# A change to a kernel

A Trainium2 kernel in raw Bass. Each change is traced through the code before it is run; then its result is given, and at the end why.

## The inputs

From the reference program:

~~~python
kernel_name = 'mk_metaformer_d1_conv_nchw512_r4_9ae4a3'
~~~

The reference program's inputs, by name, type and shape:

~~~text
x: float32 [16, 128, 48, 48]
L0_conv_norm_w: float32 [128]
L0_conv_norm_b: float32 [128]
L0_conv_fc1_w: float32 [128, 8]
L0_conv_fc1_b: float32 [8]
L0_conv_fc2_w: float32 [8, 128]
L0_conv_fc2_b: float32 [128]
L0_conv_Win: float32 [4, 32, 64]
L0_conv_conv_w: float32 [4, 32, 1, 3, 3]
L0_conv_conv_b: float32 [4, 32]
L0_conv_Wx: float32 [4, 10, 32]
L0_conv_Wdt: float32 [4, 32, 8]
L0_conv_dt_bias: float32 [4, 32]
L0_conv_A_log: float32 [4, 32, 1]
L0_conv_Dp: float32 [4, 32]
L0_conv_onorm_w: float32 [4, 32]
L0_conv_onorm_b: float32 [4, 32]
L0_conv_Wout: float32 [4, 32, 32]
L0_conv_proj_w: float32 [128, 128]
L0_conv_proj_b: float32 [128]
L0_conv_skip_scale: float32 [1]
L0_ffn_gate_weight: float32 [128, 16]
L0_ffn_w1: float32 [16, 128, 128]
L0_ffn_b1: float32 [16, 128]
L0_ffn_w2: float32 [16, 128, 128]
L0_ffn_b2: float32 [16, 128]
~~~

## The kernel

This version passes the check below. Parts that the changes do not touch are left out, as marked.

~~~python
from contextlib import ExitStack
import concourse.bass as bass
from concourse import mybir
ALU = mybir.AluOpType
ACT = mybir.ActivationFunctionType
AX_X = mybir.AxisListType.X
F32 = mybir.dt.float32
F32R = mybir.dt.float32r
U32 = mybir.dt.uint32
B, C, HH, WW = 16, 128, 48, 48
L = HH * WW
KD = 4
DC = C // KD
E, DFF = 16, 128
CAP = L // E * 2
R1 = C // 16
TH = 3
TL = L // TH
CH = TL // 2
CR = CH // WW
PW = WW + 2
PL = (HH + 2) * PW
SL = HH * PW
QL = L // 4
QH = QL // 2
NT = 6
TT = QL // NT
BG = 128 // E
SOFTPLUS_MAX = 40.0
MATS = ["J128", "CEN128", "CEN32", "J32", "IDENT", "WZ", "WXT", "WDTT", "WB", "WCC", "WOUT", "PROJ", "FC2"]
VECS = ["norm_w", "norm_b", "conv_b", "dt_bias", "A_log", "Dp", "onorm_w", "onorm_b", "proj_b", "fc1_b", "fc2_b",
        "skip", "eps_in", "eps_ln"]
def build_program(nc, x, mats, vecs, fc1, gate, winx, convw, w1, b1, w2, b2, out):
    x2_dram = nc.dram_tensor("x2_dram", (B, C, L), F32).ap()
    xf_parts = [nc.dram_tensor(f"xf_{n}", (B, C, L), F32).ap() for n in ("high", "low")]
    aff_dram = nc.dram_tensor("aff_dram", (B, E, L), F32).ap()
    gates_dram = nc.dram_tensor("gates_dram", (B, E, L), F32).ap()
    gate_parts = [nc.dram_tensor(f"gates_{n}", (B, E, L), F32).ap() for n in ("high", "low")]
    with ExitStack() as keep:
        def sb(name, shape, dt=F32):
            return keep.enter_context(nc.sbuf_tensor(name, shape, dt))
        psum = keep.enter_context(nc.psum_tensor("psum", [128, 8, 512], F32))
        route = Route(sb, keep.enter_context(nc.semaphore("search0")))
        mixer_phase(nc, psum, route, x, mats, vecs, fc1, gate, winx, convw, x2_dram, xf_parts, aff_dram, gates_dram, gate_parts)
        expert_phase(nc, psum, route, w1, w2, b1, b2, x2_dram, xf_parts, aff_dram, gates_dram, gate_parts, out)
def wait(eng, semaphore, value):
    if not isinstance(value, int) or value > 0:
        eng.wait_ge(semaphore, value)
def slot(psum, s):
    return psum[:, 2 * s:2 * s + 2, 0:CH]
def third(t):
    return slice(t * TL, (t + 1) * TL)
def halves(ap):
    return ap.rearrange("p (a n) -> p a n", a=2)
def done(b, t=TH - 1):
    return b * TH + (t + 1)
def in_order(k, image, c):
    if k % 2:
        image = image[:, ::-1, ::-1]
    if k >= 2:
        image = image.rearrange("p h w -> p w h")
    return image[:, c * CR:(c + 1) * CR, :]
class Route:
    BITS = 30
    STEP, INIT = 5, 2
    def __init__(self, sb, steps):
        self.steps = steps
        self.A = sb("affinities", [128, L])
        self.thr, self.cand, self.take, self.bit = (sb(n, [128, 1], U32) for n in ("thr", "cand", "take", "bit"))
        self.cnt = sb("cnt", [128, 1])
    def init(self, v, step):
        v.memset(self.thr[:], 0).then_inc(step, 1)
        v.memset(self.bit[:], 2 ** (self.BITS - 1)).then_inc(step, 1)
    def search(self, v, step, n, reached):
        base = n * self.STEP + self.INIT
        v.wait_ge(step, base)
        v.tensor_tensor(self.cand[:], self.thr[:], self.bit[:], ALU.bitwise_or).then_inc(step, 1)
        v.wait_ge(step, base + 1)
        v.tensor_scalar(reached, self.A[:], self.cand[:].bitcast(F32), 0.0, ALU.is_ge, ALU.add,
                        accum_out=self.cnt[:]).then_inc(step, 1)
        v.wait_ge(step, base + 2)
        v.tensor_scalar(self.take[:], self.cnt[:], float(CAP), self.bit[:], ALU.is_ge, ALU.mult).then_inc(step, 1)
        v.wait_ge(step, base + 3)
        v.tensor_tensor(self.thr[:], self.thr[:], self.take[:], ALU.bitwise_or).then_inc(step, 1)
        v.tensor_scalar(self.bit[:], self.bit[:], 1, None, ALU.logical_shift_right).then_inc(step, 1)
    def gates(self, v, step, stages, W, Q, gated):
        A, cnt, t = self.A[:], self.cnt[:], self.thr[:].bitcast(F32)
        n = self.INIT + self.BITS * self.STEP
        for stage in stages:
            if stage == 0:
                v.wait_ge(step, n)
                v.tensor_scalar(W, A, t, 0.0, ALU.is_gt, ALU.add, accum_out=cnt).then_inc(step, 1)
            elif stage == 1:
                v.wait_ge(step, n + 1)
                v.tensor_scalar(cnt, cnt, -1.0, float(CAP), ALU.mult, ALU.add).then_inc(step, 1)
                v.tensor_scalar(Q, A, t, None, ALU.is_equal).then_inc(step, 1)
            elif stage == 2:
                v.wait_ge(step, n + 3)
                v.tensor_tensor_scan(W, Q, Q, 0.0, ALU.add, ALU.max).then_inc(step, 1)
            elif stage == 3:
                v.wait_ge(step, n + 4)
                v.scalar_tensor_tensor(Q, W, cnt, Q, ALU.is_le, ALU.mult).then_inc(step, 1)
            elif stage == 4:
                v.wait_ge(step, n + 5)
                v.scalar_tensor_tensor(Q, A, t, Q, ALU.is_gt, ALU.add).then_inc(step, 1)
            elif stage == 5:
                v.wait_ge(step, n + 6)
# ... lines 108 to 111 left out
            else:
                v.wait_ge(step, n + 8)
                v.tensor_tensor(self.A[:].bitcast(F32R), W, Q, ALU.subtract).then_inc(gated, 1)
    def store_gates(self, sp, group, W, Q, gates_dram, gate_parts, stored):
        images = slice(group * BG, (group + 1) * BG)
        for dst, src in ((gates_dram, W), (gate_parts[0], Q), (gate_parts[1], self.A[:])):
            sp.dma_start(dst[images].rearrange("b e n -> (b e) n"), src).then_inc(stored, 16)
def mixer_phase(nc, psum, route, x, mats, vecs, fc1, gate, winx, convw, x2_dram, xf_parts, aff_dram, gates_dram,
                gate_parts):
    SEARCH_FROM = 10
    PER = route.BITS // (B - 1 - SEARCH_FROM)
    with ExitStack() as ctx:
        def sb(name, shape):
            return ctx.enter_context(nc.sbuf_tensor(name, shape, F32))
        def sem(name):
            return ctx.enter_context(nc.semaphore(name))
        m_all = sb("m_all", [128, len(MATS), 128])
        M = {n: m_all[:, i, :] for i, n in enumerate(MATS)}
        v_all = sb("v_all", [128, len(VECS)])
        V = {n: v_all[:, i:i + 1] for i, n in enumerate(VECS)}
# ... lines 132 to 141 left out
        X = [sb(f"X{i}", [128, L]) for i in range(2)]
        XS = [sb(f"XS{i}", [128, PL]) for i in range(2)]
        zsum = [sb(f"zsum{i}", [128, TH]) for i in range(2)]
        stack = sb("stack", [96, KD, SL])
        SQ = sb("SQ", [128, L])
        RS = sb("RS", [128, L])
        U = sb("U", [128, L])
        ZS = sb("ZS", [128, L])
        CLXM = sb("CLXM", [128, L])
        DH = sb("DH", [128, L])
        DA = sb("DA", [128, L])
        DU = sb("DU", [128, L])
        G = sb("G", [128, L])
        XF = G
        XF_HIGH, XF_LOW = (buf[:].bitcast(F32R) for buf in (ZS, DU))
        X2 = sb("X2", [128, L])
        se1 = sb("se1", [R1, 1])
        sex = sb("sex", [128, 1])
        s1 = sb("s1", [128, 3])
        LGT = sb("LGT", [128, QL])
# ... lines 162 to 164 left out
        names = ("consts a_loaded gates_ready gates_stored border_zero prep_exp prep_vec prep_mm prep_done x_loaded stacked x2_stored high_stored low_stored aff_stored "
# ... lines 166 to 168 left out
                 "yc_pe sq2 var2_pe ln2 rstd2 yn g "
                 "out_pe xm cen3_pe sq3 var3_pe ln3 rstd3 proj_pe pr x2 "
                 "cen4_pe sq4 var4_pe ln4 rstd4 xf xf_high xf_low "
                 "skipped dpu_pool dpu lg_pe lg_copy lgt_pe lg_max lg_sub lg_exp lg_sum lg_rec aff_ready afft_pe afft").split()
        S = {n: sem("m_" + n) for n in names}
        search = route.steps
        def run(eng, front, mid, tail, gate_of_last=None, begin_search=None):
            def pair(b0, searching, ends=False):
                for par in range(2):
                    b = b0 + par
                    last = ends and par == 1
                    mid(b, par, searching)
                    if not last:
                        front(b + 1, 1 - par)
                    tail(b, par, last, searching)
            front(0, 0)
            pair(0, False)
            if begin_search:
                with eng.Fori(1, SEARCH_FROM // 2) as i:
                    pair(i * 2, False)
                begin_search()
            with eng.Fori(SEARCH_FROM // 2 if begin_search else 1, B // 2 - 1) as i:
                pair(i * 2, True)
            pair(B - 2, True, ends=True)
            if gate_of_last:
                gate_of_last()
        def after_first(b):
            return not (isinstance(b, int) and b == 0)
        block = ctx.enter_context(nc.Block())
        @block.sync
        def _(sp):
            for dst, src in ((m_all[:], mats), (v_all[:], vecs), (fc1s[:], fc1), (gates[:, 0:E], gate),
                             (winxs[:], winx), (convws[:], convw)):
                sp.dma_start(dst, src).then_inc(S["consts"], 16)
            def load(b, par):
                sp.dma_start(X[par][:], x[b]).then_inc(S["x_loaded"], 16)
            def front(b, par):
                wait(sp, S["xs"], done(b))
                wait(sp, S["conv_pe"], b * TH)
                for j in range(3):
                    for k in range(KD):
                        sp.dma_start(stack[DC * j:DC * j + DC, k, :],
                                     XS[par][DC * k:DC * k + DC, j * PW:j * PW + SL]).then_inc(S["stacked"], 16)
            def mid(b, par, searching):
                if not (isinstance(b, int) and b == B - 1):
                    wait(sp, S["x2"], b * TH)
                    load(b + 1, 1 - par)
                if after_first(b):
                    store_affinities(b)
            def tail(b, par, last, searching):
                wait(sp, S["x2"], done(b))
                sp.dma_start(x2_dram[b], X2[:]).then_inc(S["x2_stored"], 16)
                wait(sp, S["xf_high"], done(b))
                sp.dma_start(xf_parts[0][b], ZS[:]).then_inc(S["high_stored"], 16)
                wait(sp, S["xf_low"], done(b))
                sp.dma_start(xf_parts[1][b], DU[:]).then_inc(S["low_stored"], 16)
            def store_affinities(b):
                wait(sp, S["afft"], b)
                for j in range(4):
                    sp.dma_start(aff_dram[b - 1, :, j * QL:(j + 1) * QL],
                                 LGT[32 * j:32 * j + E, :]).then_inc(S["aff_stored"], 16)
            def begin_search():
                wait(sp, S["aff_stored"], 64 * (SEARCH_FROM - 1))
                sp.dma_start(route.A[:], aff_dram[0:BG].rearrange("b e n -> (b e) n")).then_inc(S["a_loaded"], 16)
            load(0, 0)
            def gate_of_last():
                wait(sp, S["gates_ready"], 1)
                route.store_gates(sp, 0, XS[B % 2][:, 0:L], X[B % 2][:], gates_dram, gate_parts, S["gates_stored"])
                store_affinities(B)
            run(sp, front, mid, tail, gate_of_last, begin_search)
            for s in ("x2_stored", "high_stored", "low_stored"):
                wait(sp, S[s], 16 * B)
            wait(sp, S["aff_stored"], 64 * B)
            wait(sp, S["gates_stored"], 16 * 3)
        @block.gpsimd
        def _(pool):
            for i in range(2):
                nc.gpsimd.memset(XS[i][:], 0.0).then_inc(S["border_zero"], 1)
            nc.gpsimd.memset(aff[:], 0.0).then_inc(S["border_zero"], 1)
            nc.gpsimd.memset(gates[:, E:32], 0.0).then_inc(S["border_zero"], 1)
            def front(b, par):
                pass
            def mid(b, par, searching):
                wait(pool, S["low_stored"], b * 16)
                for t in range(TH):
                    wait(pool, S["delta"], done(b, t))
                    wait(pool, S["u"], done(b, t))
                    nc.gpsimd.tensor_tensor(DU[:, third(t)], DH[:, third(t)], U[:, third(t)],
                                            ALU.mult).then_inc(S["du_pool"], 1)
                for t in range(TH - 1):
                    wait(pool, S["hc"], done(b, t))
                    wait(pool, S["skipped"], b * (TH - 1) + (t + 1))
                    nc.gpsimd.tensor_tensor(DU[:, third(t)], DU[:, third(t)], CLXM[:, third(t)],
                                            ALU.add).then_inc(S["dpu_pool"], 1)
            def tail(b, par, last, searching):
                wait(pool, S["yc_pe"], done(b))
                for t in range(TH):
                    wait(pool, S["xf"], done(b, t))
                    wait(pool, S["xf_high"], done(b, t))
                    nc.gpsimd.tensor_tensor(XF_LOW[:, third(t)], XF[:, third(t)], ZS[:, third(t)],
                                            ALU.subtract).then_inc(S["xf_low"], 1)
            run(pool, front, mid, tail)
        @block.scalar
        def _(act):
            def rstd(ln, ps, b, t, out_sem, eps, scale=1.0):
                nc.scalar.activation(halves(RS[:, third(t)]), slot(psum, ps), ACT.Ln, bias=V[eps],
                                     scale=scale).then_inc(S[ln], 1)
                wait(act, S[ln], done(b, t))
                nc.scalar.activation(RS[:, third(t)], RS[:, third(t)], ACT.Exp, scale=-0.5).then_inc(S[out_sem], 1)
# ... lines 278 to 282 left out
            def norm(squares, rstds):
                squares(0)
                squares(1)
                rstds(0)
                squares(2)
                rstds(1)
                rstds(2)
            def front(b, par):
                def squares(t):
                    wait(act, S["cen1_pe"], done(b, t))
                    if after_first(b):
                        wait(act, S["var2_pe"], done(b - 1, t))
                    nc.scalar.activation(halves(SQ[:, third(t)]), slot(psum, 1 + t), ACT.Square).then_inc(S["sq1"], 1)
                def rstds(t):
                    wait(act, S["var1_pe"], done(b, t))
                    if after_first(b):
                        wait(act, S["yn"], done(b - 1, t))
                    rstd("ln1", 0, b, t, "rstd1", "eps_in", 1.0 + 1e-5)
# ... lines 301 to 306 left out
            def copy_logits(b):
                wait(act, S["lg_pe"], b)
                wait(act, S["aff_stored"], (b - 1) * 64)
                nc.scalar.activation(LGT[:].rearrange("p (a n) -> p a n", a=2), psum[:, 4:6, 0:QH],
                                     ACT.Copy).then_inc(S["lg_copy"], 1)
            def exp_logits(b):
                wait(act, S["lg_sub"], b)
                nc.scalar.activation(lg[:], lg[:], ACT.Exp).then_inc(S["lg_exp"], 1)
            def copy_affinities(b):
                wait(act, S["afft_pe"], b)
                nc.scalar.activation(LGT[:].rearrange("p (a n) -> p a n", a=2), psum[:, 4:6, 0:QH],
                                     ACT.Copy).then_inc(S["afft"], 1)
            def mid(b, par, searching):
# ... lines 320 to 338 left out
                def decay(t):
                    wait(act, S["delta"], done(b, t))
                    nc.scalar.activation(DA[:, third(t)], DH[:, third(t)], ACT.Exp, scale=a_neg).then_inc(S["decay"], 1)
                def skipped(t):
                    nc.scalar.activation(CLXM[:, third(t)], U[:, third(t)], ACT.Copy, scale=V["Dp"]).then_inc(S["skipped"], 1)
# ... lines 344 to 358 left out
                def squares(t):
                    if t == 1 and after_first(b):
                        copy_affinities(b)
                    wait(act, S["yc_pe"], done(b, t))
                    nc.scalar.activation(halves(SQ[:, third(t)]), slot(psum, 1 + t), ACT.Square).then_inc(S["sq2"], 1)
                def rstds(t):
                    wait(act, S["var2_pe"], done(b, t))
                    rstd("ln2", 0, b, t, "rstd2", "eps_ln")
                norm(squares, rstds)
            def tail(b, par, last, searching):
                for t in range(TH):
                    wait(act, S["cen3_pe"], done(b, t))
                    wait(act, *((S["var2_pe"], done(b, t)) if last else (S["var1_pe"], done(b + 1, t))))
                    nc.scalar.activation(halves(SQ[:, third(t)]), slot(psum, t), ACT.Square).then_inc(S["sq3"], 1)
                for t in range(TH):
                    wait(act, S["var3_pe"], done(b, t))
                    wait(act, *((S["yn"], done(b, t)) if last else (S["xn"], done(b + 1, t))))
                    rstd("ln3", (3, 0, 1)[t], b, t, "rstd3", "eps_ln")
                def squares(t):
                    wait(act, S["cen4_pe"], done(b, t))
                    wait(act, S["var3_pe"], done(b, t))
                    nc.scalar.activation(halves(SQ[:, third(t)]), slot(psum, 1 + t), ACT.Square).then_inc(S["sq4"], 1)
                def rstds(t):
                    wait(act, S["var4_pe"], done(b, t))
                    wait(act, S["pr"], done(b, t))
                    rstd("ln4", 0, b, t, "rstd4", "eps_ln")
# ... lines 385 to 389 left out
            def gate_of_last():
                copy_logits(B)
                exp_logits(B)
                copy_affinities(B)
            run(act, front, mid, tail, gate_of_last)
        @block.vector
        def _(dve):
            v = nc.vector
            wait(dve, S["consts"], 16 * 6)
            for dx in range(3):
                v.tensor_tensor(wconv[:, :, dx, :], winxs[:], convws[:, :, dx, :], ALU.mult).then_inc(S["prep_vec"], 1)
            v.tensor_scalar(projw[:], M["PROJ"], V["norm_w"], None, ALU.mult).then_inc(S["prep_vec"], 1)
            v.tensor_scalar(fc2_neg, V["fc2_b"], -1.0, None, ALU.mult).then_inc(S["prep_vec"], 1)
            wait(dve, S["prep_exp"], 1)
            v.tensor_scalar(a_neg, a_exp, -1.0, None, ALU.mult).then_inc(S["prep_vec"], 1)
            wait(dve, S["prep_mm"], 3)
            v.tensor_copy(wdelta[:], psum[:, 0, 0:128]).then_inc(S["prep_done"], 1)
            v.tensor_copy(projc[:], psum[:, 2, 0:128]).then_inc(S["prep_done"], 1)
            v.tensor_tensor(proj_c, psum[:, 4, 0:1], V["proj_b"], ALU.add).then_inc(S["prep_done"], 1)
            wait(dve, S["prep_vec"], 6)
            wait(dve, S["prep_done"], 3)
            wait(dve, S["border_zero"], 4)
            def interior(par, t):
                return XS[par][:].rearrange("p (h w) -> p h w", w=PW)[:, 1 + 16 * t:17 + 16 * t, 1:1 + WW]
            def rows(ap):
                return ap.rearrange("p (a h w) -> p a h w", a=2, w=WW)
            def ps_rows(s):
                return slot(psum, s).rearrange("p a (h w) -> p a h w", w=WW)
            def front(b, par):
                for t in range(TH):
                    wait(dve, S["rstd1"], done(b, t))
                    v.scalar_tensor_tensor(interior(par, t).rearrange("p (a h) w -> p a h w", a=2), ps_rows(1 + t),
                                           V["norm_w"], rows(RS[:, third(t)]), ALU.mult, ALU.mult).then_inc(S["xn"], 1)
            def mid(b, par, searching):
# ... lines 424 to 426 left out
                for t in range(TH):
                    wait(dve, S["pre_pe"], done(b, t))
                    v.tensor_scalar(halves(CLXM[:, third(t)]), slot(psum, (3, 0, 1)[t]), V["dt_bias"], SOFTPLUS_MAX,
                                    ALU.add, ALU.min).then_inc(S["clamped"], 1)
                if after_first(b):
                    shift_logits(b)
                wait(dve, S["yc_pe"], b * TH)
                def delta(t):
                    wait(dve, S["sp_ln"], done(b, t))
                    v.scalar_tensor_tensor(halves(DH[:, third(t)]), slot(psum, (3, 0, 1)[t]), V["dt_bias"],
                                           halves(CLXM[:, third(t)]), ALU.add, ALU.max).then_inc(S["delta"], 1)
                def dbu(t):
                    wait(dve, S["bc_pe"], done(b, t))
                    wait(dve, S["du_pool"], done(b, t))
                    v.tensor_tensor(halves(DU[:, third(t)]), halves(DU[:, third(t)]), slot(psum, (3, 0, 1)[t]),
                                    ALU.mult).then_inc(S["dbu"], 1)
                def scan(t):
                    wait(dve, S["decay"], done(b, t))
                    wait(dve, S["dbu"], done(b, t))
                    if t:
                        wait(dve, S["h"], done(b, t - 1))
                    v.tensor_tensor_scan(DH[:, third(t)], DA[:, third(t)], DU[:, third(t)],
                                         DH[:, t * TL - 1:t * TL] if t else 0.0, ALU.mult, ALU.add).then_inc(S["h"], 1)
                def hc(t):
                    wait(dve, S["cc_pe"], done(b, t))
                    wait(dve, S["h"], done(b, t))
                    v.tensor_tensor(halves(DU[:, third(t)]), halves(DH[:, third(t)]), slot(psum, (2, 3, 0)[t]),
                                    ALU.mult).then_inc(S["hc"], 1)
# ... lines 455 to 469 left out
                v.scalar_tensor_tensor(DU[:, third(TH - 1)], U[:, third(TH - 1)], V["Dp"], DU[:, third(TH - 1)],
                                       ALU.mult, ALU.add).then_inc(S["dpu"], 1)
                wait(dve, S["sex_exp"], b + 1)
                wait(dve, S["xm"], b * TH)
                v.tensor_scalar(s1[:, 0:1], sex[:], 1.0, None, ALU.add).then_inc(S["se_add"], 1)
                wait(dve, S["se_add"], b * 2 + 1)
                v.reciprocal(s1[:, 1:2], s1[:, 0:1]).then_inc(S["se_add"], 1)
# ... lines 477 to 480 left out
                for t in range(TH):
# ... lines 482 to 486 left out
                    v.scalar_tensor_tensor(G[:, third(t)], G[:, third(t)], V["onorm_b"], ZS[:, third(t)],
                                           ALU.add, ALU.mult).then_inc(S["g"], 1)
                if searching:
                    find_gates(b, par, range(3, 4))
            def tail(b, par, last, searching):
# ... lines 492 to 500 left out
                for t in range(TH):
# ... lines 502 to 506 left out
                    v.scalar_tensor_tensor(X2[:, third(t)], X2[:, third(t)], proj_c, X[par][:, third(t)],
                                           ALU.add, ALU.add).then_inc(S["x2"], 1)
                if searching:
                    find_gates(b, par, range(5, PER + 2 * (isinstance(b, int) and b == B - 1)))
                wait(dve, S["out_pe"], done(b))
                for t in range(TH):
                    wait(dve, S["rstd4"], done(b, t))
                    v.tensor_tensor(halves(XF[:, third(t)]), slot(psum, 1 + t), halves(RS[:, third(t)]),
                                    ALU.mult).then_inc(S["xf"], 1)
            def banks(ap):
                return ap.rearrange("p (a i) j -> p a (i j)", a=2)
            def shift_logits(b):
                wait(dve, S["lgt_pe"], b)
                lp = psum[0:TT, 4:6, 0:NT // 2 * 128].rearrange("p a (g e) -> p a g e", e=32)[:, :, :, 0:E]
                v.tensor_reduce(banks(lgst[:, 0]), lp, AX_X, ALU.max).then_inc(S["lg_max"], 1)
                wait(dve, S["lg_max"], b)
                v.tensor_tensor(lg[:].rearrange("p (a i) j e -> p a (i j) e", a=2), lp,
                                banks(lgst[:, 0]).unsqueeze(3).to_broadcast([TT, 2, NT * 2, E]),
                                ALU.subtract).then_inc(S["lg_sub"], 1)
            def affinities(b):
                wait(dve, S["lg_exp"], b)
                v.tensor_reduce(lgst[:, 1], lg[:], AX_X, ALU.add).then_inc(S["lg_sum"], 1)
                wait(dve, S["lg_sum"], b)
                v.reciprocal(lgst[:, 2], lgst[:, 1]).then_inc(S["lg_rec"], 1)
                wait(dve, S["lg_rec"], b)
                wait(dve, S["afft_pe"], b - 1)
                v.tensor_tensor(aff[:, :, :, 0:E], lg[:], lgst[:, 2].unsqueeze(3).to_broadcast([TT, NT, 4, E]),
                                ALU.mult).then_inc(S["aff_ready"], 1)
            def begin_search():
                route.init(v, search)
                wait(dve, S["a_loaded"], 16)
            def find_gates(b, par, stages):
                if isinstance(b, int) and b == B - 1:
                    route.gates(v, search, stages, XS[1 - par][:, 0:L], X[1 - par][:], S["gates_ready"])
                else:
                    for n in stages:
                        route.search(v, search, (b - SEARCH_FROM) * PER + n, DA[:])
            def gate_of_last():
                shift_logits(B)
                affinities(B)
            run(dve, front, mid, tail, gate_of_last, begin_search)
        @block.tensor
        def _(pe):
            mm = nc.tensor.matmul
            def full(s, w, src, t):
                for a in range(2):
                    last = mm(psum[:, 2 * s + a, 0:CH], w, src[:, t * TL + a * CH:t * TL + (a + 1) * CH],
                              start=True, stop=True)
                return last
# ... lines 556 to 562 left out
            def norm(centre, variance):
                centre(0)
                centre(1)
                variance(0)
                centre(2)
                variance(1)
                variance(2)
            def front(b, par):
                wait(pe, S["x_loaded"], b * 16 + 16)
                def centre(t):
                    if after_first(b):
                        wait(pe, S["yn"], done(b - 1, t))
                    full(1 + t, M["CEN128"], X[par], t).then_inc(S["cen1_pe"], 1)
                def variance(t):
                    wait(pe, S["sq1"], done(b, t))
                    if t:
                        wait(pe, S["ln1"], done(b, t - 1))
                    elif after_first(b):
                        wait(pe, S["ln2"], done(b - 1))
                    full(0, M["J128"], SQ, t).then_inc(S["var1_pe"], 1)
                norm(centre, variance)
            def logits(b):
                wait(pe, S["xf"], b * TH)
                for a in range(2):
                    for j in range(4):
                        at = j * QL + a * QH
                        last = mm(psum[32 * j:32 * j + 32, 4 + a, 0:QH], gates[:], XF[:, at:at + QH], start=True, stop=True)
                last.then_inc(S["lg_pe"], 1)
            def transpose_logits(b):
                wait(pe, S["lg_copy"], b)
                for n in range(NT):
                    bank, col = 4 + n // 3, n % 3 * 128
                    last = nc.tensor.transpose(psum[0:TT, bank, col:col + 128], LGT[:, n * TT:(n + 1) * TT], M["IDENT"])
                last.then_inc(S["lgt_pe"], 1)
            def transpose_affinities(b):
                wait(pe, S["aff_ready"], b)
                for n in range(NT):
                    bank, col = 4 + n // 3, n % 3 * TT
                    last = nc.tensor.transpose(psum[:, bank, col:col + TT], aff[:, n].rearrange("p j e -> p (j e)"),
                                               M["IDENT"][0:TT, 0:TT])
                last.then_inc(S["afft_pe"], 1)
            def mid(b, par, searching):
# ... lines 605 to 641 left out
                def spread_b(t):
                    wait(pe, S["delta"], done(b, t))
                    full((3, 0, 1)[t], M["WB"], U, t).then_inc(S["bc_pe"], 1)
                def spread_c(t):
                    if t == 0:
                        wait(pe, S["sex_exp"], b + 1)
                    else:
                        wait(pe, S["dbu"], done(b, t - 1))
                    full((2, 3, 0)[t], M["WCC"], U, t).then_inc(S["cc_pe"], 1)
# ... lines 651 to 658 left out
                def centre(t):
                    if t == 0:
                        wait(pe, S["dbu"], done(b))
                    if t == 1 and after_first(b):
                        transpose_affinities(b)
                        wait(pe, S["afft"], b)
                    if t < TH - 1:
                        wait(pe, S["dpu_pool"], b * (TH - 1) + (t + 1))
                    else:
                        wait(pe, S["dpu"], b + 1)
                    full(1 + t, M["CEN32"], DU, t).then_inc(S["yc_pe"], 1)
                def variance(t):
                    wait(pe, S["sq2"], done(b, t))
                    if t == 0:
                        wait(pe, S["hc"], done(b))
                    else:
                        wait(pe, S["ln2"], done(b, t - 1))
                    full(0, M["J32"], SQ, t).then_inc(S["var2_pe"], 1)
                norm(centre, variance)
            def tail(b, par, last_image, searching):
                wait(pe, S["g"], done(b))
                for t in range(TH):
                    wait(pe, *((S["yn"], done(b, t)) if last_image else (S["xn"], done(b + 1, t))))
                    for a in range(2):
                        for k in range(KD):
                            seq = G[:].rearrange("p (h w) -> p h w", w=WW)
                            last = mm(psum[32 * k:32 * k + 32, 2 * (1 + t) + a, 0:CH], M["WOUT"][:, 32 * k:32 * k + 32],
                                      in_order(k, seq, 2 * t + a), start=True, stop=True)
                    last.then_inc(S["out_pe"], 1)
                wait(pe, *((S["ln2"], done(b)) if last_image else (S["ln1"], done(b + 1))))
                for t in range(TH):
                    wait(pe, S["xm"], done(b, t))
                    full(t, M["CEN128"], CLXM, t).then_inc(S["cen3_pe"], 1)
                for t in range(TH):
                    wait(pe, S["sq3"], done(b, t))
                    full((3, 0, 1)[t], M["J128"], SQ, t).then_inc(S["var3_pe"], 1)
                for t in range(TH):
                    if t:
                        wait(pe, S["ln3"], done(b, t - 1))
                    full((2, 3, 0)[t], projc[:], CLXM, t).then_inc(S["proj_pe"], 1)
                def centre(t):
                    if t == 0:
                        wait(pe, S["ln3"], done(b))
                    wait(pe, S["x2"], done(b, t))
                    full(1 + t, M["CEN128"], X2, t).then_inc(S["cen4_pe"], 1)
                def variance(t):
                    wait(pe, S["sq4"], done(b, t))
                    if t == 0:
                        wait(pe, S["pr"], done(b))
                    else:
                        wait(pe, S["ln4"], done(b, t - 1))
                    full(0, M["J128"], SQ, t).then_inc(S["var4_pe"], 1)
                norm(centre, variance)
            def gate_of_last():
                logits(B)
                transpose_logits(B)
                wait(pe, S["lg_sub"], B)
                transpose_affinities(B)
            run(pe, front, mid, tail, gate_of_last)
def expert_phase(nc, psum, route, w1, w2, b1, b2, x2_dram, xf_parts, aff_dram, gates_dram, gate_parts, out):
    P = B // 2
    TP = 2 * TH
    UN = TP * E
    GROUP_P = BG // 2
    SEARCHED = 3
    PER = Route.BITS // SEARCHED
    LAG_PARTS = 1
    LAG_OUT = 3
    LAG_FIN = 4
    NH, NGB = 4, 4
    LOADS = 7
    R3 = 64 + E
    with ExitStack() as ctx:
        def sb(name, shape, dt=F32):
            return ctx.enter_context(nc.sbuf_tensor(name, shape, dt))
        def sem(name):
            return ctx.enter_context(nc.semaphore(name))
        w1p = [sb(f"w1p{i}", [128, E, DFF], F32R) for i in range(2)]
        w2p = [sb(f"w2p{i}", [128, E, C], F32R) for i in range(2)]
        b1s = sb("b1s", [128, E])
        b2s = sb("b2s", [R3, C])
        b2p = sb("b2p", [R3, C], F32R)
        W, Q = sb("W", [128, L]), sb("Q", [128, L])
        XFP = [[sb(f"xfp{t}_{i}", [128, TL], F32R) for i in range(2)] for t in range(TH)]
        X2 = [sb(f"x2{t}", [128, TL]) for t in range(TH)]
        GRP = [sb(f"grp{t}", [R3, TL], F32R) for t in range(TH)]
        GQ = [sb(f"gq{t}", [128, E // 4, TL]) for t in range(TH)]
        Hd_all = sb("hd_all", [128, NH, TL])
        Hd = [Hd_all[:, i, :] for i in range(NH)]
        HP = [[sb(f"hp{i}_{j}", [128, TL], F32R) for j in range(2)] for i in range(NH)]
        GB_all = sb("gb_all", [128, NGB, TL])
        GB = [GB_all[:, i, :] for i in range(NGB)]
        whole = [m[:].rearrange("p a n -> p (a n)")[:, 0:E * 128].rearrange("p (e n) -> p e n", e=E)
                 for m in (Hd_all, GB_all)]
        loaded, stored = [sem(f"e_loaded{t}") for t in range(TH)], [sem(f"e_stored{t}") for t in range(TH)]
        pool_turn = sem("e_pool_turn")
        w_loaded = [sem(f"e_w_loaded{n}") for n in range(2)]
        b_loaded, w_high, w_low, zeros, b2_high, b2_low = (
            sem("e_" + n) for n in ("b_loaded", "w_high", "w_low", "zeros", "b2_high", "b2_low"))
        a_loaded, gates_ready, gates_stored = sem("e_a_loaded"), sem("e_gates_ready"), sem("e_gates_stored")
        search1 = sem("e_search1")
        layer1, gelu, gates_spread, gated, high, low, layer2, fin = (
            sem("e_" + n) for n in ("layer1", "gelu", "gates_spread", "gated", "high", "low", "layer2", "fin"))
        block = ctx.enter_context(nc.Block())
        def units(eng, step, lag):
            for u in range(UN):
                step(0, u, False)
            with eng.Fori(1, P) as p:
                for u in range(UN):
                    step(p, u, False)
            for u in range(lag):
                step(P, u, True)
        def behind(p, u, lag):
            if u >= lag:
                return not (isinstance(p, int) and p == P), p, u - lag
            return not (isinstance(p, int) and p == 0), p - 1, u - lag + UN
        def thirds(p, th):
            return p * TP + (th + 1)
        def inputs(p, th):
            return (p * 2 + (th // TH + 1)) * (16 * LOADS)
        @block.sync
        def _(sp):
            def load(p, th):
                t, b = th % TH, p * 2 + th // TH
                for part, src in zip(XFP[t], xf_parts):
                    sp.dma_start(part[:].bitcast(F32), src[b, :, third(t)]).then_inc(loaded[t], 16)
                sp.dma_start(GQ[t][0:97:32, :, :],
                             gates_dram[b, :, third(t)].rearrange("(q j) n -> q j n", q=4)).then_inc(loaded[t], 16)
                for row, n in ((0, 0), (32, 0), (64, 1)):
                    sp.dma_start(GRP[t][row:row + E, :].bitcast(F32), gate_parts[n][b, :, third(t)]).then_inc(loaded[t], 16)
                sp.dma_start(X2[t][:], x2_dram[b, :, third(t)]).then_inc(loaded[t], 16)
            def store(p, th):
                t, b = th % TH, p * 2 + th // TH
                sp.wait_ge(fin, thirds(p, th))
                sp.dma_start(out[b, :, third(t)], X2[t][:]).then_inc(stored[t], 16)
                sp.wait_ge(stored[t], (b + 1) * 16)
            def pairs(first, end):
                with sp.Fori(first, end) as p:
                    for th in range(TP):
                        store(p, th - TH)
                        load(p, th)
            sp.dma_start(whole[0], w1).then_inc(w_loaded[0], 16)
            sp.dma_start(whole[1], w2).then_inc(w_loaded[1], 16)
            sp.dma_start(b1s[:], b1).then_inc(b_loaded, 16)
            sp.wait_ge(zeros, 1 + TH)
            for row in (0, 32, 64):
                sp.dma_start(b2s[row:row + E, :], b2).then_inc(b_loaded, 16)
            for t in range(TH):
                load(0, t)
            sp.dma_start(route.A[:], aff_dram[BG:B].rearrange("b e n -> (b e) n")).then_inc(a_loaded, 16)
            for t in range(TH):
                store(0, t)
                load(0, t + TH)
            pairs(1, GROUP_P)
            sp.wait_ge(gates_ready, 1)
            route.store_gates(sp, 1, W[:], Q[:], gates_dram, gate_parts, gates_stored)
            sp.wait_ge(gates_stored, 16 * 3)
            pairs(GROUP_P, P)
            for t in range(TH):
                store(P, t - TH)
        @block.gpsimd
        def _(pool):
            def step(p, u, late):
                th, e = divmod(u, E)
                if e == 0:
                    pool.wait_ge(loaded[th % TH], inputs(p, th))
                wait(pool, gated, p * UN + (u - NGB + 1))
                wait(pool, gates_spread, p * UN + u)
                pool.sem_inc(pool_turn, 1)
                q, j = divmod(e, 4)
                nc.gpsimd.partition_broadcast(GB[u % NGB], GQ[th % TH][32 * q:32 * q + 1, j, :]).then_inc(gates_spread, 1)
            pool.wait_ge(w_high, 2)
            nc.gpsimd.tensor_tensor(w2p[1][:], whole[1], w2p[0][:].bitcast(F32), ALU.subtract).then_inc(w_low, 1)
            pool.wait_ge(w_low, 2)
            units(pool, step, 0)
        @block.tensor
        def _(pe):
            def product(s, weights, parts, before=False, close=True):
                passes = [(0, 0), (0, 1), (1, 0)]
                for n, (i, j) in enumerate(passes):
                    for a in range(2):
                        last = nc.tensor.matmul(psum[:, 2 * s + a, 0:CH], weights[i], parts[j][:, a * CH:(a + 1) * CH],
                                                start=(n == 0 and not before), stop=(n == 2 and close))
                return last
            def step(p, u, late):
                if not late:
                    th, e = divmod(u, E)
                    if e == 0:
                        pe.wait_ge(loaded[th % TH], inputs(p, th))
                    wait(pe, gelu, p * UN + (u - 1))
                    product(u % 2, [w[:, e, :] for w in w1p], XFP[th % TH]).then_inc(layer1, 1)
                there, p, u = behind(p, u, LAG_OUT)
                if not there:
                    return
                th, e = divmod(u, E)
                s = 2 + th % 2
                if e == 0:
                    wait(pe, fin, thirds(p, th - 2))
                    for a in range(2):
                        nc.tensor.matmul(psum[:, 2 * s + a, 0:CH], b2p[:], GRP[th % TH][:, a * CH:(a + 1) * CH],
                                         start=True, stop=False)
                pe.wait_ge(low, p * UN + (u + 1))
                product(s, [w[:, e, :] for w in w2p], HP[u % NH], before=True, close=(e == E - 1)).then_inc(layer2, 1)
            pe.wait_ge(w_low, 2)
            pe.wait_ge(b2_low, 1)
            units(pe, step, LAG_OUT)
        @block.scalar
        def _(act):
            def step(p, u, late):
                if not late:
                    e = u % E
                    act.wait_ge(layer1, p * UN + (u + 1))
                    wait(act, low, p * UN + (u - NH + 1))
                    nc.scalar.activation(halves(Hd[u % NH]), slot(psum, u % 2), ACT.Gelu_apprx_tanh,
                                         bias=b1s[:, e:e + 1]).then_inc(gelu, 1)
                there, p, u = behind(p, u, LAG_PARTS)
                if not there:
                    return
                act.wait_ge(gated, p * UN + (u + 1))
                wait(act, layer2, p * UN + (u - NH + 1))
                nc.scalar.activation(HP[u % NH][0][:], Hd[u % NH], ACT.Copy).then_inc(high, 1)
            for n, parts in enumerate((w1p, w2p)):
                act.wait_ge(w_loaded[n], 16)
                nc.scalar.activation(parts[0][:], whole[n], ACT.Copy).then_inc(w_high, 1)
            act.wait_ge(b_loaded, 64)
            nc.scalar.activation(b2p[:], b2s[:], ACT.Copy).then_inc(b2_high, 1)
            act.wait_ge(w_low, 2)
            units(act, step, LAG_PARTS)
        @block.vector
        def _(dve):
            v = nc.vector
            def step(p0, u0, late):
                there, p, u = behind(p0, u0, LAG_FIN)
                if there and u % E == E - 1:
                    th = u // E
                    t = th % TH
                    dve.wait_ge(layer2, p * UN + (u + 1))
                    dve.wait_ge(loaded[t], inputs(p, th))
                    v.tensor_tensor(halves(X2[t][:]), slot(psum, 2 + th % 2), halves(X2[t][:]), ALU.add).then_inc(fin, 1)
                if not late:
                    dve.wait_ge(gelu, p0 * UN + (u0 + 1))
                    dve.wait_ge(gates_spread, p0 * UN + (u0 + 1))
                    v.tensor_tensor(Hd[u0 % NH], Hd[u0 % NH], GB[u0 % NGB], ALU.mult).then_inc(gated, 1)
                there, p, u = behind(p0, u0, LAG_PARTS)
                if there:
                    dve.wait_ge(high, p * UN + (u + 1))
                    v.tensor_tensor(HP[u % NH][1][:], Hd[u % NH], HP[u % NH][0][:].bitcast(F32),
                                    ALU.subtract).then_inc(low, 1)
            def pair(p, searching=False, gates=False):
                for u in range(UN):
                    step(p, u, False)
                    n, at = divmod(u, UN // PER)
                    if searching and at == 4 and n < PER:
                        route.search(v, search1, p * PER + n, Q[:])
                    if gates and at == 4 and n < 8:
                        route.gates(v, search1, [n], W[:], Q[:], gates_ready)
            for g in GRP:
                v.memset(g[:].bitcast(F32), 0.0).then_inc(zeros, 1)
            v.memset(b2s[:], 0.0).then_inc(zeros, 1)
            route.init(v, search1)
            dve.wait_ge(w_high, 1)
            v.tensor_tensor(w1p[1][:], whole[0], w1p[0][:].bitcast(F32), ALU.subtract).then_inc(w_low, 1)
            dve.wait_ge(b2_high, 1)
            rows = slice(32, 32 + E)
            v.tensor_tensor(b2p[rows, :], b2s[rows, :], b2p[rows, :].bitcast(F32), ALU.subtract).then_inc(b2_low, 1)
            dve.wait_ge(w_low, 2)
            dve.wait_ge(a_loaded, 16)
            pair(0, searching=True)
            with dve.Fori(1, SEARCHED) as p:
                pair(p, searching=True)
            pair(SEARCHED, gates=True)
            with dve.Fori(SEARCHED + 1, P) as p:
                pair(p)
            for u in range(LAG_FIN):
                step(P, u, True)
def kernel(**inputs):
    import numpy as np
    import concourse.bacc as bacc
    from concourse.bass_utils import run_bass_kernel_spmd as run
    w = {n: np.asarray(a) for n, a in inputs.items()}
    p = {n.removeprefix("L0_conv_"): a for n, a in w.items() if n.startswith("L0_conv_")}
    f = {n.removeprefix("L0_ffn_"): a for n, a in w.items() if n.startswith("L0_ffn_")}
    f32 = np.float32
    def blocks(of, rows=DC, cols=DC):
        m = np.zeros((128, 128), f32)
        for k in range(KD):
            m[k * rows:(k + 1) * rows, k * cols:(k + 1) * cols] = of(k)
        return m
# ... lines 947 to 954 left out
    m["WDTT"] = blocks(lambda k: p["Wdt"][k].T, 8, DC)
    m["WB"] = blocks(lambda k: np.broadcast_to(p["Wx"][k, 8][:, None], (DC, DC)))
    m["WCC"] = blocks(lambda k: np.broadcast_to(p["Wx"][k, 9][:, None], (DC, DC)))
    m["WOUT"] = blocks(lambda k: p["Wout"][k])
    m["PROJ"] = p["proj_w"]
    m["FC2"][:R1] = p["fc2_w"]
    vecs = np.zeros((128, len(VECS)), f32)
    for i, n in enumerate(VECS):
        if n == "skip":
            vecs[:, i] = p["skip_scale"][0]
        elif n == "eps_in":
            vecs[:, i] = 1e-5 * 1e-6
        elif n == "eps_ln":
            vecs[:, i] = 1e-5
        else:
            flat = p[n].reshape(-1)
            vecs[:len(flat), i] = flat
    winx = np.tile(p["Win"][:, :, :DC].transpose(1, 0, 2), (3, 1, 1))
    taps = p["conv_w"][:, :, 0].transpose(2, 0, 3, 1)
    convw = np.repeat(taps, DC, axis=0)
    arrays = {
        "x": w["x"].reshape(B, C, L),
        "mats": np.stack([m[n] for n in MATS], axis=1),
        "vecs": vecs,
        "fc1": p["fc1_w"],
        "gate": f["gate_weight"],
        "winx": winx,
        "convw": convw,
        "w1": f["w1"].transpose(1, 0, 2),
        "b1": f["b1"].T,
        "w2": f["w2"].transpose(1, 0, 2),
        "b2": f["b2"],
    }
    arrays = {n: np.ascontiguousarray(a) for n, a in arrays.items()}
    nc = bacc.Bacc("TRN2", target_bir_lowering=False, num_devices=1)
    args = [nc.dram_tensor("in_" + n, a.shape, mybir.dt.from_np(a.dtype), kind="ExternalInput").ap()
            for n, a in arrays.items()]
    out = nc.dram_tensor("out", (B, C, L), F32, kind="ExternalOutput").ap()
# ... lines 993 to 996 left out
~~~

## The check

Each version is built for the chip and then run in the instruction-level simulator with its race detector on. The run must end, and the outputs must be finite and agree with the reference within bounds. A version can fail by a data race, a semaphore race, a deadlock, NaN or inf, wrong values, a read of memory that it has not written, or a refusal by the build. The simulator fills memory that was never written with NaN and refuses most reads of bytes that still belong to an earlier tile.

## Change 1, to the kernel above

~~~diff
--- before.py
+++ after.py
@@ -31,7 +31,6 @@
 VECS = ["norm_w", "norm_b", "conv_b", "dt_bias", "A_log", "Dp", "onorm_w", "onorm_b", "proj_b", "fc1_b", "fc2_b",
         "skip", "eps_in", "eps_ln"]
 def build_program(nc, x, mats, vecs, fc1, gate, winx, convw, w1, b1, w2, b2, out):
-    x2_dram = nc.dram_tensor("x2_dram", (B, C, L), F32).ap()
     xf_parts = [nc.dram_tensor(f"xf_{n}", (B, C, L), F32).ap() for n in ("high", "low")]
     aff_dram = nc.dram_tensor("aff_dram", (B, E, L), F32).ap()
     gates_dram = nc.dram_tensor("gates_dram", (B, E, L), F32).ap()
@@ -41,8 +40,8 @@
             return keep.enter_context(nc.sbuf_tensor(name, shape, dt))
         psum = keep.enter_context(nc.psum_tensor("psum", [128, 8, 512], F32))
         route = Route(sb, keep.enter_context(nc.semaphore("search0")))
-        mixer_phase(nc, psum, route, x, mats, vecs, fc1, gate, winx, convw, x2_dram, xf_parts, aff_dram, gates_dram, gate_parts)
-        expert_phase(nc, psum, route, w1, w2, b1, b2, x2_dram, xf_parts, aff_dram, gates_dram, gate_parts, out)
+        mixer_phase(nc, psum, route, x, mats, vecs, fc1, gate, winx, convw, out, xf_parts, aff_dram, gates_dram, gate_parts)
+        expert_phase(nc, psum, route, w1, w2, b1, b2, xf_parts, aff_dram, gates_dram, gate_parts, out)
 def wait(eng, semaphore, value):
     if not isinstance(value, int) or value > 0:
         eng.wait_ge(semaphore, value)
@@ -715,7 +714,7 @@
                 wait(pe, S["lg_sub"], B)
                 transpose_affinities(B)
             run(pe, front, mid, tail, gate_of_last)
-def expert_phase(nc, psum, route, w1, w2, b1, b2, x2_dram, xf_parts, aff_dram, gates_dram, gate_parts, out):
+def expert_phase(nc, psum, route, w1, w2, b1, b2, xf_parts, aff_dram, gates_dram, gate_parts, out):
     P = B // 2
     TP = 2 * TH
     UN = TP * E
@@ -725,8 +724,9 @@
     LAG_PARTS = 1
     LAG_OUT = 3
     LAG_FIN = 4
+    LAG_STORE = 6
     NH, NGB = 4, 4
-    LOADS = 7
+    LOADS = 6
     R3 = 64 + E
     with ExitStack() as ctx:
         def sb(name, shape, dt=F32):
@@ -740,7 +740,9 @@
         b2p = sb("b2p", [R3, C], F32R)
         W, Q = sb("W", [128, L]), sb("Q", [128, L])
         XFP = [[sb(f"xfp{t}_{i}", [128, TL], F32R) for i in range(2)] for t in range(TH)]
-        X2 = [sb(f"x2{t}", [128, TL]) for t in range(TH)]
+        YS = [sb(f"ys{t}", [128, TL]) for t in range(TH)]
+        rows_of = sb("rows_of", [128, B, TH], U32)
+        out_rows = out.rearrange("b c (t n) -> (b c t) n", t=TH)
         GRP = [sb(f"grp{t}", [R3, TL], F32R) for t in range(TH)]
         GQ = [sb(f"gq{t}", [128, E // 4, TL]) for t in range(TH)]
         Hd_all = sb("hd_all", [128, NH, TL])
@@ -757,6 +759,7 @@
             sem("e_" + n) for n in ("b_loaded", "w_high", "w_low", "zeros", "b2_high", "b2_low"))
         a_loaded, gates_ready, gates_stored = sem("e_a_loaded"), sem("e_gates_ready"), sem("e_gates_stored")
         search1 = sem("e_search1")
+        rows_ready = sem("e_rows_ready")
         layer1, gelu, gates_spread, gated, high, low, layer2, fin = (
             sem("e_" + n) for n in ("layer1", "gelu", "gates_spread", "gated", "high", "low", "layer2", "fin"))
         block = ctx.enter_context(nc.Block())
@@ -786,16 +789,12 @@
                              gates_dram[b, :, third(t)].rearrange("(q j) n -> q j n", q=4)).then_inc(loaded[t], 16)
                 for row, n in ((0, 0), (32, 0), (64, 1)):
                     sp.dma_start(GRP[t][row:row + E, :].bitcast(F32), gate_parts[n][b, :, third(t)]).then_inc(loaded[t], 16)
-                sp.dma_start(X2[t][:], x2_dram[b, :, third(t)]).then_inc(loaded[t], 16)
-            def store(p, th):
-                t, b = th % TH, p * 2 + th // TH
+            def freed(p, th):
                 sp.wait_ge(fin, thirds(p, th))
-                sp.dma_start(out[b, :, third(t)], X2[t][:]).then_inc(stored[t], 16)
-                sp.wait_ge(stored[t], (b + 1) * 16)
             def pairs(first, end):
                 with sp.Fori(first, end) as p:
                     for th in range(TP):
-                        store(p, th - TH)
+                        freed(p, th - TH)
                         load(p, th)
             sp.dma_start(whole[0], w1).then_inc(w_loaded[0], 16)
             sp.dma_start(whole[1], w2).then_inc(w_loaded[1], 16)
@@ -807,7 +806,7 @@
                 load(0, t)
             sp.dma_start(route.A[:], aff_dram[BG:B].rearrange("b e n -> (b e) n")).then_inc(a_loaded, 16)
             for t in range(TH):
-                store(0, t)
+                freed(0, t)
                 load(0, t + TH)
             pairs(1, GROUP_P)
             sp.wait_ge(gates_ready, 1)
@@ -815,10 +814,17 @@
             sp.wait_ge(gates_stored, 16 * 3)
             pairs(GROUP_P, P)
             for t in range(TH):
-                store(P, t - TH)
+                sp.wait_ge(stored[t], B * 16)
         @block.gpsimd
         def _(pool):
-            def step(p, u, late):
+            def add_to_out(p, th, spread):
+                t, b = th % TH, p * 2 + th // TH
+                pool.wait_ge(gates_spread, spread)
+                pool.wait_ge(fin, thirds(p, th))
+                nc.gpsimd.indirect_dma_start(out_rows, bass.IndirectOffsetOnAxis(rows_of[:, b, t:t + 1], 0), YS[t][:], None,
+                                             compute_op=ALU.add).then_inc(stored[t], 16)
+                pool.drain()
+            def step(p, u):
                 th, e = divmod(u, E)
                 if e == 0:
                     pool.wait_ge(loaded[th % TH], inputs(p, th))
@@ -827,10 +833,19 @@
                 pool.sem_inc(pool_turn, 1)
                 q, j = divmod(e, 4)
                 nc.gpsimd.partition_broadcast(GB[u % NGB], GQ[th % TH][32 * q:32 * q + 1, j, :]).then_inc(gates_spread, 1)
+                spread = p * UN + u + 1
+                there, p, u = behind(p, u, LAG_STORE)
+                if there and u % E == E - 1:
+                    add_to_out(p, u // E, spread)
+            nc.gpsimd.iota(rows_of[:], [[C * TH, B], [1, TH]], base=0, channel_multiplier=TH).then_inc(rows_ready, 1)
+            pool.wait_ge(rows_ready, 1)
             pool.wait_ge(w_high, 2)
             nc.gpsimd.tensor_tensor(w2p[1][:], whole[1], w2p[0][:].bitcast(F32), ALU.subtract).then_inc(w_low, 1)
             pool.wait_ge(w_low, 2)
-            units(pool, step, 0)
+            for p in range(P):
+                for u in range(UN):
+                    step(p, u)
+            add_to_out(P - 1, TP - 1, P * UN)
         @block.tensor
         def _(pe):
             def product(s, weights, parts, before=False, close=True):
@@ -893,8 +908,8 @@
                     th = u // E
                     t = th % TH
                     dve.wait_ge(layer2, p * UN + (u + 1))
-                    dve.wait_ge(loaded[t], inputs(p, th))
-                    v.tensor_tensor(halves(X2[t][:]), slot(psum, 2 + th % 2), halves(X2[t][:]), ALU.add).then_inc(fin, 1)
+                    wait(dve, stored[t], (p * 2 + th // TH) * 16)
+                    v.tensor_copy(halves(YS[t][:]), slot(psum, 2 + th % 2)).then_inc(fin, 1)
                 if not late:
                     dve.wait_ge(gelu, p0 * UN + (u0 + 1))
                     dve.wait_ge(gates_spread, p0 * UN + (u0 + 1))
~~~

### Trace

1. The diff, hunk by hunk.
- `build_program`: `x2_dram` goes; the mixer receives `out` in its place.
- `expert_phase`: parameter `x2_dram` dropped; `LAG_STORE = 6`; `LOADS` 7 to 6.
- `X2[t]` becomes `YS[t]` (same shape); new `rows_of` U32 [128, 16, 3]; view `out_rows` [6144, 768]; semaphore `rows_ready`.
- Sync `load` loses the `X2` load; `store` becomes `freed` (only the wait on `fin`); final waits `stored[t] >= 256`.
- Pool: `add_to_out` (indirect accumulating DMA of `YS[t]` into `out_rows`, increments `stored[t]`, then `drain`); `iota`; loop unrolled in Python; one trailing `add_to_out`.
- Vector: the wait on `loaded[t]` becomes a wait on `stored[t]`; the add becomes a copy from slot `2 + th % 2` (banks 4-7) into `YS[t]`.

2. Is `out` fully written before the first accumulate? The mixer's `dma_start(x2_dram[b], X2[:])` now writes `out[b]` for b = 0..15, adding 16 to `x2_stored` each. The mixer's sync stream ends with `wait(sp, S[s], 16 * B)` for `x2_stored`. In the expert block, sync issues `load(0, t)` after that wait; pool waits on `loaded[0] >= inputs(0, 0)` at u = 0, before any `add_to_out`. The Trainium skill (DMA: Bandwidth & Descriptors) states that the full increment means the data has landed, and warns that an accumulating DMA beside another access of the same bytes loses writes. The chain x2_stored = 256, load, `loaded`, pool puts every mixer write before every accumulate.

3. Does `LOADS` match? Per `load`: 2 `XFP` parts, 1 `GQ`, 3 `GRP` = 6 DMAs, 96 counts. `inputs(0,0)` = 96, `inputs(0,3)` = 192, `inputs(7,5)` = 16·96 = 1536. Each `loaded[t]` gets one load per image, 16 images, 1536. The count agrees. Can a later load help meet an earlier wait? `load(0,3)` follows `freed(0,0)`, `fin >= 1`, which follows `layer2 >= 16`, which follows `low`, `gated`, `gates_spread` and so pool's and PE's waits on `loaded[0] >= 96`. Both waiters have passed before the semaphore moves on.

4. What went with `store`? The store DMA and `sp.wait_ge(stored[t], (b + 1) * 16)`, which guarded the reload of `X2[t]`. That reload is gone. Reloads of `XFP[t]`, `GQ[t]`, `GRP[t]` still follow `fin >= thirds(p, th - 3)`. `fin` for that third follows `layer2` of its last unit, whose increment sits on the last matmul; the Trainium skill (TensorE: Matmul & The Clock Gate) states that matmuls complete in program order, so the `XFP` and `GRP` readers are done. The `GQ` readers are done through `gated`, which waits on `gates_spread`. The dropped vector wait on `loaded[t]` protected only the `X2` read.

5. Are the indices right? `iota` gives `rows_of[c, b, t]` = 3c + 384b + t. `out_rows` row for (b, c, t) is (128b + c)·3 + t = 384b + 3c + t. Equal. Largest: 384·15 + 381 + 2 = 6143, the last row. One DMA names 128 distinct rows of 768 elements, matching `YS[t]` [128, 768], so no index repeats; different (b, t) give disjoint rows. `b` is a Python int because the pool loop is unrolled, so `rows_of[:, b, t:t + 1]` is static. `pool.wait_ge(rows_ready, 1)` directly after `iota` orders the write before any read. Source and destination are F32 in SBUF and DRAM, and accumulate plus indirect on GpSimd is the engine the DMA page requires. Growth in SBUF is 192 bytes per partition.

6. When does `add_to_out` fire? Let g = 96p + u. With lag 6, the lagged unit has `u % 16 == 15` at g = 21, 37, 53, 69, 85 (th 0..4 of p = 0). At p = 1, u = 5: `behind` gives p = 0, u = 95, th = 5. At p = 0, u < 6, `there` is false. At p = 7 the loop covers (6,5) and (7,0..4); the trailing call covers (7,5). Total 48 calls, 16 per t, `stored[t]` reaches 256, meeting sync's final waits.

7. Can pool's new waits deadlock? At g = 21 it waits `gates_spread >= 22`, raised by the broadcast just issued, and `fin >= 1`. Vector raises `fin` to 1 at step u0 = 19 (lag 4), needing `layer2 >= 16`. PE raises that at step 18, needing `low >= 16` (vector step 16) and `gelu >= 17`. Earlier vector steps need `gates_spread` up to 19. All lie below 22, so `fin` arrives without pool's progress. Trailing call: `gates_spread >= 768`, `fin >= thirds(7,5)` = 48; vector's late step u0 = 3 gives (7, 95) and the 48th increment, after PE's late step 2 makes `layer2` 768. Met.

8. Can vector's new wait deadlock? It waits `stored[t] >= 16b`. For b = 0 `wait` skips the zero. For (0, th 3), step 67: `stored[0] >= 16`, DMA issued at pool g = 21. For (1, th 0), step 115: `stored[0] >= 32`, issued at pool g = 69, needing `fin >= 4` from step 67. For (7, 5): `stored[2] >= 240`, the add of (7, 2) at pool g = 725. The producer always stands 46 units earlier, and no cycle forms.

9. Are the `YS[t]` accesses ordered? The copy carries `.then_inc(fin, 1)`; the DMA read follows `pool.wait_ge(fin, thirds(p, th))`. The next overwrite, for image b, follows `stored[t] >= 16b`, the completion of image b−1's DMA. Can two DMAs be in flight on one `stored[t]`? The DMA of image b waits on a `fin` raised after vector saw `stored[t] >= 16b`, so the previous one is complete, and each wait value has exactly one set of increments that meets it. `YS[t]` is first written by the copy, wholly (2 × 384 columns), before the first read.

10. PSUM: the copy reads banks 4-5 or 6-7 after `layer2 >= p*UN + u + 1`; PE restarts that slot after `wait(pe, fin, thirds(p, th - 2))`. Both lines stand unchanged and still bracket the read.

11. Pool neighbours. The indirect DMA follows a `partition_broadcast`; the wait `gates_spread >= spread` holds it until that broadcast completes, and `pool.drain()` precedes the next step's `sem_inc` and broadcast. The two touch disjoint tiles. Unrolling puts 768 steps in one stream; the Trainium skill does not say that a stream has a length limit. `front`, `gates`, `kernel`, `mid` and `tail` are partly left out; the mixer body is unchanged.

12. Values: out = x2 + expert sum, the same fp32 addition once per element as before.

13. Forecast. No fault follows from the printed lines. The riskiest new access is the accumulating read of `out`, closed by `wait(sp, S[s], 16 * B)` chained through `loaded`; next is the `YS[t]` overwrite, closed by `wait(dve, stored[t], (p * 2 + th // TH) * 16)`. The remaining doubt lies in the builder accepting the U32 `iota` and indirect accumulate. The version is expected to pass.

Verdict before the run: it passes the check (chance of passing: 77 in 100).

### Result

The version passed the check. It also gave the right result on a Trainium2 chip.

## Why change 1 passed

A near version failed with a data race:

~~~text
RaceCondition: Serialization hazard (Pool instruction with Q7 core 2 reading SBUF partitions 32-47 then Pool instruction with Q7 core 0 reading SBUF partitions 32-47): the earlier instruction completes at semaphore $187 >= 16 and engine Pool has only waited for $187 >= 0 when the current instruction issues; two Q7 cores both reading, or both writing, the same 16 SBUF partitions at the same time can corrupt data and hang the Pool engine (seen on trn2 hardware). Make the Pool engine wait for the earlier instruction's completion before it issues the current one.
Earlier instruction:
[cut]
~~~

From that version to this one:

~~~diff
--- before.py
+++ after.py
@@ -760,5 +760,5 @@
         a_loaded, gates_ready, gates_stored = sem("e_a_loaded"), sem("e_gates_ready"), sem("e_gates_stored")
         search1 = sem("e_search1")
-        rows_ready, described = sem("e_rows_ready"), sem("e_described")
+        rows_ready = sem("e_rows_ready")
         layer1, gelu, gates_spread, gated, high, low, layer2, fin = (
             sem("e_" + n) for n in ("layer1", "gelu", "gates_spread", "gated", "high", "low", "layer2", "fin"))
@@ -823,6 +823,6 @@
                 pool.wait_ge(fin, thirds(p, th))
                 nc.gpsimd.indirect_dma_start(out_rows, bass.IndirectOffsetOnAxis(rows_of[:, b, t:t + 1], 0), YS[t][:], None,
-                                             compute_op=ALU.add, engine_sem=described).then_inc(stored[t], 16)
-                pool.wait_ge(described, thirds(p, th))
+                                             compute_op=ALU.add).then_inc(stored[t], 16)
+                pool.drain()
             def step(p, u):
                 th, e = divmod(u, E)
~~~

The tightest place is the Pool queue around `indirect_dma_start`. The message states the deciding rule: two Q7 cores reading the same 16 SBUF partitions at once is a hazard, so Pool must see the earlier instruction complete before issuing the next.

The pair is cut from the message. The earlier instruction completes at a count of 16, which fits the first accumulate on a `stored[t]`. The later one, core 0 reading partitions 32-47, is likely `partition_broadcast` from `GQ[...][32 * q:32 * q + 1, j, :]` with q = 1. The first `add_to_out` fires at u = 21, and the next step has e = 6, q = 1, partition 32.

The near version waited only `pool.wait_ge(described, thirds(p, th))`, which the checker did not count, since Pool had waited for `$187 >= 0`. On trn2 this has been seen to corrupt data and hang the engine, as the message says; the near version was not run on a chip. This version has `pool.drain()` instead and passes. On the other side, `pool.wait_ge(gates_spread, spread)` holds the DMA until the preceding broadcast completes.

The Trainium skill (GPSIMD Engine Reference) says of read after write that consecutive Pool instructions are no barrier between cores. The message asks for a completion wait on `$187`; the checker accepted a drain instead, and the chip run of this version was right.

The trace in hindsight. Step 11 named both closing lines, `gates_spread >= spread` and `pool.drain()`, but rested on "The two touch disjoint tiles". That holds for the tiles and misses the message's rule, which goes by Q7 cores reading the same 16 partitions. Step 13 therefore ranked the `out` read as riskiest and left out the drain.

Step 7: "Earlier vector steps need `gates_spread` up to 19" is true: `fin` at step 19 precedes that step's own wait, so the steps up to 18 need at most 19. 

The result settles the doubts on the U32 `iota`, the indirect accumulate and the unrolled 768 steps. Step 2 rested on the mixer's sync stream, which is printed in full.

To carry over. When an indirect DMA issued from GpSimd is added among other Pool instructions such as `partition_broadcast`, check that each neighbour in which a different Q7 core reads, or writes, the same 16 SBUF partitions is separated by a completion wait or `pool.drain()`. Disjoint tiles are not enough when different Q7 cores read the same 16 partitions.
